# A change to a kernel

A Trainium2 kernel in raw Bass. Each change is traced through the code before it is run; then its result is given, and at the end why.

## The inputs

From the reference program:

~~~python
kernel_name = 'mk_recurrent_d1_jaxref_r8_2b962f'
~~~

The reference program's inputs, by name, type and shape:

~~~text
L0_attn_x: float32 [16, 256, 128]
L0_attn_wq: float32 [32, 4, 4]
L0_attn_wk: float32 [32, 4, 4]
L0_attn_wv: float32 [32, 4, 4]
L0_attn_wi: float32 [4, 384]
L0_attn_bi: float32 [4]
L0_attn_wf: float32 [4, 384]
L0_attn_bf: float32 [4]
L0_attn_ln_w: float32 [128]
L0_ffn_router_w: float32 [128, 8]
L0_ffn_router_b: float32 [8]
L0_ffn_w1: float32 [8, 128, 1024]
L0_ffn_b1: float32 [8, 1024]
L0_ffn_w2: float32 [8, 512, 128]
L0_ffn_b2: float32 [8, 128]
~~~

## The kernel

This version passes the check below. Parts that the changes do not touch are left out, as marked.

~~~python
import itertools
from contextlib import ExitStack
import concourse.bass as bass
from concourse import mybir
F32 = mybir.dt.float32
F32R = mybir.dt.float32r
BF16 = mybir.dt.bfloat16
I32 = mybir.dt.int32
ALU = mybir.AluOpType
ACT = mybir.ActivationFunctionType
AX = mybir.AxisListType
P = 128
def mlstm_moe_block(nc, x, wq, wk, wv, wi, bi, wf, bf, ln_w, router_w, router_b, w1, b1, w2, b2, out):
    B, S, D = x.shape
    NTOK = B * S
    T = NTOK // P
    NH = bi.shape[0]
    DH = D // NH
    DA = DH + 1
    E = w1.shape[0]
    H2 = w1.shape[2]
    HID = H2 // 2
    HC = HID // P
    R = B * NH
    NBLK = T + E - 1
    NX = 4
    CH = 3
    assert NBLK % CH == 0 and S == 2 * P and D == P and R == 64
    NCH = NBLK // CH
    XG = 8
    TG = T // XG
    NV = (T + 2) // 3
    DVE_VL = (3, 5, 7, 8, 10)
    GS = 8
    FORGET = 3
    PICK_BANK = (2, 3, 3, 4)
    PICK_COL = (0, 0, S, 0)
    NBS = B // 4
    RIGHTS = {0: ((1, 2), (1, 3))}
    RIGHTS.update({b: ((2 + (b - 1) // 4, (b - 1) % 4),) for b in range(1, 4 * (NBS - 2) + 1)})
    NEG = -1.0e30
    GROUPS = [(0, 4), (4, 4), (8, 4), (12, 4)]
    NPC = 8
    TP = T // NPC
    NSTEPS = 35
    SMALL = 27
    SQUARES_AT = {1: (0,), 2: (1,), 3: (2, 3), 4: (4,), 5: (5,), 6: (6, 7)}
    STEPS_AT = {2: 1, 3: 1, 4: 2, 5: 1, 6: 2, 7: 1, 8: 5, 9: 5, 10: 5, 11: 4, 12: 2, 13: 2, 14: 2, 15: 2}
    GAMMA_AT = {11: 0, 12: 1, 14: 2, 15: 3}
    LATE = 9
    JL = NBLK - LATE
    CL = JL // CH
    SOLO = 8
    PRODUCTS_AT = {33: (0, 1), 34: (2, 3), 35: (4, 5), 36: (6, 7)}
    ADDS_AT = {37: (5, 6, 7)}
    POOL_ADDS = (0, 1, 2, 3, 4)
    JOINS_AT = {37: (0,), 38: (1, 2), 39: (3, 4), 40: (5, 6, 7, 8)}
    TOKENS_AT = {CH * c + 1: (c,) for c in range(6)}
    TOKENS_AT.update({17: (6, 7), 18: (8,), 20: (9,), 22: (10,), 25: (11,), 28: (12,)})
    GATHERS_AT = {18 + i: (i,) for i in range(LATE)}
    ROWS_AT = {8: (0,), 9: (1, 2, 3)}
    assert JL % CH == 0
    SCAT_AT = [0, 0] + [b for b in range(2, 14) for _ in range(2 if b in (2, 3, 4, 5, 7, 9) else 3)]
    assert len(SCAT_AT) == T
    GT = 8
    EPS_LN = 1e-5
    EPS_N = 1e-8
    NL = E + 2 * NH
    VL = D + NL
    BIG = 3.0e38
    xs_dram = nc.dram_tensor("xs_sorted", (NBLK * P, D), F32).ap()
    y_dram = nc.dram_tensor("y_tokens", (NTOK, D), F32).ap()
    sx_dram = nc.dram_tensor("s_and_x", (NTOK, 2 * D), F32).ap()
    sx_t = sx_dram.rearrange("(b p k) c -> b p k c", p=P, k=2)
    out_rows = out.rearrange("b s d -> (b s) d")
    nrow_dram = nc.dram_tensor("negated_rows", (E, H2), F32).ap()
# ... lines 77 to 81 left out
    with ctx:
        def sb(name, shape, dt=F32):
            return ctx.enter_context(nc.sbuf_tensor(name, shape, dt))
        def sem(name):
            return ctx.enter_context(nc.semaphore(name))
        x_sb = sb("x_sb", [P, T, D])
        xn = sb("xn", [P, T, D])
        xnT = sb("xnT", [P, NTOK])
        u_all = sb("u_all", [P, T, NH, DA])
        w1_sb = sb("w1_sb", [P, E, H2])
        yg = xnT[:, :].rearrange("p (t d) -> p t d", d=D)
        u_flat = u_all[:, :, :, :].rearrange("p t h c -> p (t h c)")
        gx = u_flat[:, 0:LATE * 2 * D].rearrange("p (i c) -> p i c", c=2 * D)
        wc = sb("wc", [P, 3, H2])
        xsT = sb("xsT", [P, 2, D])
        w2_sb = sb("w2_sb", [P, E * HC * D])
        xs_sb = sb("xs_sb", [P, NX, CH, D])
        ident = sb("ident", [P, P])
        ident_bf = sb("ident_bf", [P, P], BF16)
        tril = sb("tril", [P, P], BF16)
        ones_bf = sb("ones_bf", [P, P], BF16)
        zeros = sb("zeros", [P, S])
        block4 = sb("block4", [P, P])
        center = sb("center", [P, NH, DH])
        triones = sb("triones", [P, S])
        maskn = sb("maskn", [P, NH, P], BF16)
# ... lines 108 to 112 left out
        rb_sb = sb("rb_sb", [P, NL])
        gamma = sb("gamma", [P, D])
        b2_sb = sb("b2_sb", [P, E, D])
        stats = sb("stats", [P, T, 6])
        mv = sb("mv", [P, T, 2])
        NR = 64
# ... lines 119 to 145 left out
        past_i = sb("past_i", [P, NBLK], I32)
        idx = sb("idx", [P, NBLK], I32)
        left = sb("left", [P, 4, S], BF16)
        sel = sb("sel", [P, NBS, S], BF16)
        lmask = sb("lmask", [P, 2, 4])
        rmask = sb("rmask", [P, 2, NH])
        right = sb("right", [P, NH, NBS, S], BF16)
        tm = sb("tm", [P, 2, R])
        dm = sb("dm", [P, 2, NH, 3, P])
# ... lines 155 to 157 left out
        spare = sb("spare", [P, 4])
        q_all = x_sb[:, :, :].rearrange("p t d -> p (t d)")
        dflat = dm[:, :, :, :, :].rearrange("p i h m s -> p (i h m s)")
        cflat = cm[:, :, :, :, :].rearrange("p i h m s -> p (i h m s)")
        lgt = cflat[:, 0:T * NL].rearrange("p (t c) -> p t c", c=NL)
        gtok = cflat[:, 512:1152].rearrange("p (n k r) -> p n k r", n=5, r=R)
        f_tok, i_tok, f_abs, f_exp, f_one = [gtok[:, n, :, :] for n in range(5)]
        mm, nrest = [cflat[R:P, 1152 + n * S:1152 + (n + 1) * S] for n in range(2)]
        parts = cflat[:, 2176:2560].bitcast(BF16).rearrange("p (n s) -> p n s", n=3)
        gs, ns = parts[0:R, :, :], parts[R:P, :, :]
        grest = dflat[0:R, 1024:1024 + S]
        fdiff = ffn[R:P, 8 * D:8 * D + S]
        pick = dflat[:, 1536:2304].bitcast(BF16).rearrange("p (j n m) -> p j n m", j=NBS, n=3)
        sq = xn[:, :, :].rearrange("p t (h d) -> p t h d", h=NH)
        ssum, den, rden, coef, nveps, na, nb_, ny, ny2 = [cflat[:, n * T * NH:(n + 1) * T * NH] for n in range(9)]
        lz = cflat[:, 9 * T * NH:9 * T * NH + LATE * D].rearrange("p (i d) -> p i d", d=D)
        ys_sb = ffn[:, 0:2 * CH * D].rearrange("p (i n d) -> p i n d", i=2, n=CH)
        yb = ffn[:, 6 * D:8 * D].rearrange("p (i d) -> p i d", i=2)
        sy = ffn[:, 8 * D:10 * D].rearrange("p (i d) -> p i d", i=2)
        sg = dflat[:, 0:2 * HID].rearrange("p (i c t) -> p i c t", i=2, c=HC)
        uT = dflat[:, 2 * HID:4 * HID].rearrange("p (i c t) -> p i c t", i=2, c=HC)
        last_rows = wc[0:E, 0, :]
        natbd = dflat[:, 0:3 * P].rearrange("p (n m) -> p n m", n=3)
        gates_raw = dflat[0:2 * NH, 3 * P:3 * P + 3 * D]
        head_bank = ctx.enter_context(nc.psum_tensor("head_bank", [P, NH, 512], F32))
        bank = [ctx.enter_context(nc.psum_tensor(f"bank{i}", [P, 512], F32)) for i in (0, 1, 6, 7)]
        bank[2:2] = [head_bank[:, h, :] for h in range(NH)]
        xT_bank = [bank[i] for i in (0, 1, 6, 7)]
        def rows_bank(j):
            return bank[4][:, 0:P] if j >= 2 else bank[7][:, (2 + j) * P:(3 + j) * P]
        s_x = [sem(f"s_x{i}") for i in range(XG)]
        s_small = sem("s_small")
# ... lines 190 to 231 left out
        s_yst = [sem(f"s_yst{i}") for i in range(NX)]
        s_yg = [sem(f"s_yg{i}") for i in range(NPC)]
        s_norm = sem("s_norm")
        s_sy = sem("s_sy")
        s_id = sem("s_id")
        s_fina = sem("s_fina")
        s_sum = sem("s_sum")
        s_sq = sem("s_sq")
        s_prod = sem("s_prod")
        s_out = sem("s_out")
        s_wsmall = sem("s_wsmall")
# ... lines 243 to 282 left out
        s_ut = sem("s_ut")
        s_ute = sem("s_ute")
        s_ind = sem("s_ind")
        s_tri = sem("s_tri")
        s_cnt0 = sem("s_cnt0")
        s_maskc = sem("s_maskc")
        s_lc = sem("s_lc")
        s_uones = sem("s_uones")
        s_xone = sem("s_xone")
        s_xr = sem("s_xr")
        s_gamma = sem("s_gamma")
        s_yz = sem("s_yz")
        s_gm = sem("s_gm")
        s_sx = sem("s_sx")
        s_gx = [sem(f"s_gx{i}") for i in range(LATE)]
        s_late = sem("s_late")
        s_finv = sem("s_finv")
        s_finp = sem("s_finp")
        s_fin = sem("s_fin")
        NSMALL = 7
        block = ctx.enter_context(nc.Block())
        @block.sync
        def _(sp):
            def pairs_of(rows, g):
                return rows[:, g * TP:(g + 1) * TP, :].rearrange("p (b k) d -> p b (k d)", k=2)
            for i in range(XG):
                sp.dma_start(x_sb[:, i * TG:(i + 1) * TG, :], x_t[:, i * TG:(i + 1) * TG, :]).then_inc(s_x[i], 16)
            sp.dma_start(last_rows, w1[:, D - 1, :]).then_inc(s_lr, 16)
            for e in range(E):
                sp.dma_start(w1_sb[:, e, :], w1[e]).then_inc(s_w1, 16)
# ... lines 313 to 318 left out
            sp.dma_start(rows_of_p[:, 0:whole * E * D].rearrange("p (n c) -> p n c", n=whole),
                         blank.unsqueeze(1).to_broadcast([P, whole, E * D])).then_inc(s_fill, 16)
            sp.dma_start(rows_of_p[:, whole * E * D:NBLK * D], blank[:, 0:NBLK * D - whole * E * D]).then_inc(s_fill, 16)
            sp.wait_ge(s_w1, 16 * E)
            sp.dma_start(w1_sb[P - 1:P, :, :], b1.unsqueeze(0)).then_inc(s_b1, 16)
            sp.wait_ge(s_sc, 6)
            sp.dma_start(w2_sb[:, :].rearrange("p (e c d) -> p e c d", e=E, c=HC),
                         w2.rearrange("e (c p) d -> p e c d", p=P)).then_inc(s_w2, 16)
            sp.wait_ge(s_fill, 32)
            sp.dma_start(b2_sb[:, :, :], b2.partition_broadcast(P)).then_inc(s_w2, 16)
            sp.wait_ge(s_zero, 1)
            sp.wait_ge(s_sc, 9)
            sp.dma_start(y_dram.rearrange("(p n) d -> p (n d)", p=P).rearrange("p (m c) -> p m c", c=S),
                         zeros[:, :].unsqueeze(1).to_broadcast([P, T * D // S, S])).then_inc(s_yz, 16)
            def s_rows(g):
                sp.wait_ge(s_gm, g + 1)
                b0, nb = GROUPS[g]
                for b in range(b0, b0 + nb):
                    sp.dma_start(sx_t[b][:, :, 0:D], xn[:, 2 * b:2 * b + 2, :]).then_inc(s_sx, 16)
            sp.wait_ge(s_scat, 16 * T)
            for c in range(NCH):
                if c >= NX:
                    sp.wait_ge(s_xsp, (c - NX + 1) * CH)
                    sp.wait_ge(s_idx, c - NX + 1)
                sp.dma_start(xs_sb[:, c % NX, :, :],
                             xs_dram[c * CH * P:(c + 1) * CH * P, :].rearrange("(n p) d -> p n d", p=P)).then_inc(s_xs[c % NX], 16)
                if c == NX + 1:
                    sp.wait_ge(s_sc, B)
                    for g in range(NPC):
                        sp.dma_start(pairs_of(x_sb, g), x_pairs[:, g * TP // 2:(g + 1) * TP // 2, :]).then_inc(s_xr, 16)
                if c == NX + 3:
                    sp.wait_ge(s_xr, 16 * NPC)
                    for b in range(B):
                        sp.dma_start(sx_t[b][:, :, D:2 * D], x_sb[:, 2 * b:2 * b + 2, :]).then_inc(s_sx, 16)
                for g in ROWS_AT.get(c, ()):
                    s_rows(g)
            for i in range(NX):
                sp.wait_ge(s_yst[i], 16 * CH * len(range(i, CL, NX)))
            for g in range(NPC):
                sp.dma_start(pairs_of(yg, g), y_t[:, g * TP // 2:(g + 1) * TP // 2, :]).then_inc(s_yg[g], 16)
            for g in range(NPC):
                if g in POOL_ADDS:
                    sp.wait_ge(s_finp, POOL_ADDS.index(g) + 1)
                else:
                    sp.wait_ge(s_finv, g + 1 - len([i for i in POOL_ADDS if i < g]))
                sp.dma_start(out_t[:, g * TP // 2:(g + 1) * TP // 2, :], pairs_of(yg, g)).then_inc(s_out, 16)
            sp.wait_ge(s_out, 16 * NPC)
            sp.wait_ge(s_fin, 16 * LATE)
        @block.gpsimd
        def _(pool):
            pool.memset(zeros[:, :], 0.0).then_inc(s_zero, 1)
            pool.memset(ident[:, :], 0.0).then_inc(s_const, 1)
            pool.memset(block4[:, :], 1.0).then_inc(s_const, 1)
            pool.memset(center[:, :, :], -1.0 / DH).then_inc(s_const, 1)
            pool.wait_ge(s_const, 3)
            pool.affine_select(out=ident[:, :], in_=ident[:, :], compare_op=ALU.not_equal, fill=1.0,
                               base=0, pattern=[[-1, P]], channel_multiplier=1).then_inc(s_const, 1)
# ... lines 376 to 378 left out
            pool.affine_select(out=center[:, :, :], in_=center[:, :, :], compare_op=ALU.is_ge, fill=0.0,
                               base=0, pattern=[[-DH, NH], [0, DH]], channel_multiplier=1).then_inc(s_const, 1)
            pool.wait_ge(s_const, 6)
            pool.affine_select(out=b4, in_=b4, compare_op=ALU.is_ge, fill=0.0,
                               base=3, pattern=[[4, P // 4], [0, 4]], channel_multiplier=-1).then_inc(s_const, 1)
            pool.affine_select(out=center[:, :, :], in_=center[:, :, :], compare_op=ALU.is_ge, fill=0.0,
                               base=DH - 1, pattern=[[DH, NH], [0, DH]], channel_multiplier=-1).then_inc(s_const, 1)
            pool.wait_ge(s_const, 8)
            idh = ident[:, :].rearrange("p (h d) -> p h d", h=NH)
            pool.tensor_tensor(center[:, :, :], center[:, :, :], idh, ALU.add).then_inc(s_const, 1)
            pool.wait_ge(s_wsmall, 16 * 6)
            for n in (2, 0, 1):
                pool.tensor_tensor(natbd[:, n, :].rearrange("p (g i) -> p g i", i=4),
                                   block4[:, :].rearrange("p (g i) -> p g i", i=4),
                                   nat[:, n, :].unsqueeze(1).to_broadcast([P, P // 4, 4]), ALU.mult).then_inc(s_nat, 1)
            def normalised(g):
                pool.wait_ge(s_rsq, g + 1)
                for t in (GS * g + 3, GS * g + 6, GS * g + 7):
                    pool.tensor_scalar(xn[:, t, :], x_sb[:, t, :], rstd[:, t:t + 1], nmr[:, t:t + 1],
                                       ALU.mult, ALU.add).then_inc(s_xnp, 1)
            normalised(0)
# ... lines 400 to 430 left out
            pool.wait_ge(s_small, 16 * 4)
            pool.tensor_scalar(gamma[:, :], gamma[:, :], 1.0, None, ALU.add).then_inc(s_gamma, 1)
            last_of_head = gamma[:, :].rearrange("p (h d) -> p h d", h=NH)[:, :, DH - 1:DH]
            pool.wait_ge(s_gamma, 1)
            pool.tensor_scalar(last_of_head, last_of_head, -1.0, None, ALU.mult).then_inc(s_gamma, 1)
            pool.wait_ge(s_nr, 16)
            pool.wait_ge(s_w1, 16 * E)
# ... lines 438 to 440 left out
            pool.wait_ge(s_xT, T // 4)
            pool.iota(xn[:, :, D - 1:D].bitcast(I32), [[P, T], [0, 1]], base=0, channel_multiplier=1).then_inc(s_id, 1)
            pool.wait_ge(s_id, 1)
            pool.wait_ge(s_fill, 32)
            pool.wait_ge(s_pos, 1)
            for t in range(T):
                if SCAT_AT[t] != (SCAT_AT[t - 1] if t else 0):
                    pool.wait_ge(s_sc, SCAT_AT[t])
                pool.indirect_dma_start(xs_dram, bass.IndirectOffsetOnAxis(ap=pos[:, t:t + 1], axis=0),
                                        xn[:, t, :], None).then_inc(s_scat, 16)
            def gather(i):
                pool.wait_ge(s_idx, (JL + i) // CH + 1)
                pool.indirect_dma_start(gx[:, i, :], None, sx_dram, bass.IndirectOffsetOnAxis(ap=idx[:, JL + i:JL + i + 1], axis=0),
                    bounds_check=NTOK - 1, oob_is_err=False).then_inc(s_gx[i], 16)
            def add_x(g):
                ts = slice(g * TP, (g + 1) * TP)
                pool.wait_ge(s_xr, 16 * NPC)
                pool.wait_ge(s_prod, g + 1)
                pool.tensor_tensor(yg[:, ts, :], yg[:, ts, :], x_sb[:, ts, :], ALU.add).then_inc(s_finp, 1)
            def scaled(g):
                ts = slice(GT * g, GT * (g + 1))
                pool.wait_ge(s_gamma, 2)
                pool.wait_ge(s_norm, SMALL + 2 * (g + 1))
                pool.tensor_tensor(xn[:, ts, :], xn[:, ts, :], gamma[:, :].unsqueeze(1).to_broadcast([P, GT, D]), ALU.mult).then_inc(s_gm, 1)
            pool.wait_ge(s_yz, 16)
            for j in range(JL):
                pool.wait_ge(s_ye, j + 1)
                pool.wait_ge(s_idx, j // CH + 1)
                pool.indirect_dma_start(y_dram, bass.IndirectOffsetOnAxis(ap=idx[:, j:j + 1], axis=0),
                    ys_sb[:, j // CH % 2, j % CH, :], None, bounds_check=NTOK - 1, oob_is_err=False).then_inc(s_yst[j // CH % NX], 16)
                if j in GAMMA_AT:
                    scaled(GAMMA_AT[j])
                for i in GATHERS_AT.get(j, ()):
                    pool.wait_ge(s_norm, NSTEPS)
                    pool.wait_ge(s_sx, 16 * 2 * B)
                    gather(i)
            for g in POOL_ADDS:
                add_x(g)
            pool.wait_ge(s_out, 16 * NPC)
            for i in range(LATE):
                pool.wait_ge(s_late, i + 1)
                pool.indirect_dma_start(out_rows, bass.IndirectOffsetOnAxis(ap=idx[:, JL + i:JL + i + 1], axis=0),
                    lz[:, i, :], None, bounds_check=NTOK - 1, oob_is_err=False).then_inc(s_fin, 16)
        @block.scalar
        def _(act):
            act.dma_start(nat[:, 2, :], wv.rearrange("h o i -> (h o) i")).then_inc(s_wsmall, 16)
            act.dma_start(gates_raw[0:NH, :], wf).then_inc(s_wsmall, 16)
            act.dma_start(gates_raw[NH:2 * NH, :], wi).then_inc(s_wsmall, 16)
            act.dma_start(wvl[:, D:D + E], router_w).then_inc(s_wsmall, 16)
            act.dma_start(nat[:, 0, :], wq.rearrange("h o i -> (h o) i")).then_inc(s_wsmall, 16)
            act.dma_start(nat[:, 1, :], wk.rearrange("h o i -> (h o) i")).then_inc(s_wsmall, 16)
            def rsqrt_start(g):
                gt = slice(GS * g, GS * (g + 1))
                act.wait_ge(s_var, g + 1)
                act.activation(ra[:, gt], veps[:, gt], ACT.Sqrt).then_inc(s_y0, 1)
            def normalised(g):
                act.wait_ge(s_rsq, g + 1)
                for t in (GS * g + 1, GS * g + 2, GS * g + 5):
                    act.activation(xn[:, t, :], x_sb[:, t, :], ACT.Identity, scale=rstd[:, t:t + 1],
                                   bias=nmr[:, t:t + 1]).then_inc(s_xna, 1)
            def xT_copy(q):
                act.wait_ge(s_xT, q + 1)
                act.activation(xnT[:, q * 512:(q + 1) * 512], xT_bank[q % 4][:, :], ACT.Copy).then_inc(s_xTe, 1)
            def evac_vl(c):
                n = min(3, T - 3 * c)
                act.wait_ge(s_vl, c + 1)
                src = bank[2 + c % 4][:, 0:n * VL].rearrange("p (t c) -> p t c", c=VL)
                act.activation(lgt[:, 3 * c:3 * c + n, :], src[:, :, D:VL], ACT.Copy)
                act.activation(u_all[:, 3 * c:3 * c + n, :, 1:DH],
                               src[:, :, 0:D].rearrange("p t (h d) -> p t h d", h=NH)[:, :, :, 0:DH - 1], ACT.Copy).then_inc(s_vla, 1)
            act.preload_act_table_set("sqrt_and_others")
            rsqrt_start(0)
            normalised(0)
            for n, v in ((0, router_b), (E, bf), (E + NH, bi)):
                act.dma_start(rb_sb[:, n:n + v.shape[0]], v.partition_broadcast(P)).then_inc(s_small, 16)
            act.dma_start(gamma[:, :], ln_w.partition_broadcast(P)).then_inc(s_small, 16)
            act.wait_ge(s_wT, 1)
            act.activation(wvl[:, 0:D], bank[4][:, P:2 * P], ACT.Copy).then_inc(s_wts, 1)
            act.activation(wvl[:, D + E:VL], bank[4][:, 2 * P:2 * P + 2 * NH], ACT.Copy).then_inc(s_wts, 1)
            act.activation(wqk[:, :], bank[4][:, 0:P], ACT.Copy, scale=float(DH) ** -0.5).then_inc(s_wts, 1)
            rsqrt_start(1)
            xT_copy(0)
# ... lines 523 to 543 left out
            def evac_q(c):
                act.wait_ge(s_q, c + 1)
                act.activation(q_all[:, c * 512:(c + 1) * 512], xT_bank[c % 4][:, :], ACT.Copy).then_inc(s_qe, 1)
# ... lines 547 to 560 left out
            def pick_copy(j, n):
                act.wait_ge(s_picked, j + 1)
                act.activation(sel[:, j:j + n, :].rearrange("p j s -> p (j s)"), bank[2 + j][:, 0:n * S], ACT.Copy).then_inc(s_sel, 1)
            def right_rows(j, h):
                act.activation(right[:, h, j, :], sel[:, j, :], ACT.Identity, scale=rmask[:, 0, h:h + 1],
                               bias=rmask[:, 1, h:h + 1]).then_inc(s_rt, 1)
            pick_copy(0, 1)
# ... lines 568 to 575 left out
            def forget_row():
                act.wait_ge(s_fd, 1)
                act.activation(fdiff, fdiff, ACT.Exp).then_inc(s_flr, 1)
            def decay(b, m):
                act.wait_ge(s_ld, 3 * b + m + 1)
                if b >= 2:
                    act.wait_ge(s_cm, 2 * (b - 1))
                act.activation(dm[:, b % 2, :, m, :], bank[(3 * b + m) % 2][:, :].rearrange("p (h t) -> p h t", h=NH),
                               ACT.Exp).then_inc(s_dm, 1)
            def evac_u(b):
                act.wait_ge(s_ut, b + 1)
                if b >= 1:
                    act.wait_ge(s_o, b)
                act.activation(uTs[:, :], bank[6][:, 0:S], ACT.Copy).then_inc(s_ute, 1)
            def outputs(b):
                act.wait_ge(s_o, b + 1)
                if b == FORGET:
                    act.activation(tm[:, :, :], bank[7][:, 3 * P:3 * P + 2 * R].rearrange("p (k r) -> p k r", k=2), ACT.Copy).then_inc(s_tm, 1)
                act.activation(u_all[:, 2 * b:2 * b + 2, :, 0:DH],
                               bank[7][:, 0:2 * D].rearrange("p (k h d) -> p k h d", k=2, h=NH), ACT.Copy).then_inc(s_oe, 1)
            def copy_w(j):
                e = act.value_load(bexp_i[0:1, j:j + 1], min_val=0, max_val=E - 1)
                if j >= 3:
                    act.wait_ge(s_h, j - 2)
                h0 = 0 if j >= SOLO else HID
                act.activation(wc[:, j % 3, h0:H2], w1_sb[:, bass.ds(e, 1), h0:H2], ACT.Copy).then_inc(s_wc, 1)
            def evac_xs(j):
                act.wait_ge(s_xsp, j + 1)
                if j >= 2:
                    act.wait_ge(s_h, j - 1)
                act.activation(xsT[0:P - 1, j % 2, :], bank[4][0:P - 1, 0:P], ACT.Copy).then_inc(s_xse, 1)
            def first_xs():
                act.wait_ge(s_xone, 1)
                act.wait_ge(s_xsp, 2)
                act.activation(xsT[0:P - 1, :, :].rearrange("p j t -> p (j t)"), bank[7][0:P - 1, 2 * P:4 * P], ACT.Copy).then_inc(s_xse, 2)
            def squares(i):
                ts = slice(4 * i, 4 * i + 4)
                act.wait_ge(s_scat, 16 * T)
                act.wait_ge(s_ut, B)
                act.wait_ge(s_lc, i + 1)
                act.activation(sq[:, ts, :, :], u_all[:, ts, :, 1:DA], ACT.Square).then_inc(s_sq, 1)
            def gate(j):
                act.wait_ge(s_hg, j + 1)
                if j >= 2:
                    act.wait_ge(s_uu, j - 1)
                act.activation(sg[:, j % 2, :, :].rearrange("p c t -> p (c t)"), bank[2 * (j % 2) + 1][:, :],
                               ACT.Sigmoid).then_inc(s_th, 1)
            def sigmoid(j):
                act.wait_ge(s_yb, j + 1)
                if j >= 2:
                    act.wait_ge(s_ye, j - 1)
                act.activation(sy[:, j % 2, :], yb[:, j % 2, :], ACT.Sigmoid).then_inc(s_sy, 1)
# ... lines 628 to 683 left out
        def _(dve):
            chain = [0]
            def link(ins, fill=None):
                chain[0] += 1
                ins.then_inc(s_chain, 1)
                if fill:
                    nxt = next(fill, None)
                    if nxt is not None:
                        chain[0] += 1
                        nxt.then_inc(s_chain, 1)
                dve.wait_ge(s_chain, chain[0])
            def rsqrt_steps(v):
                y, y2 = ny, ny2
                yield dve.tensor_scalar(na.bitcast(I32), v.bitcast(I32), 1, None, ALU.logical_shift_right)
                yield dve.tensor_scalar(y.bitcast(I32), na.bitcast(I32), -1.0, float(0x5F3759DF), ALU.mult, ALU.add)
                for _ in range(3):
                    yield dve.tensor_tensor(na, y, y, ALU.mult)
                    yield dve.scalar_tensor_tensor(nb_, na, -0.5, v, ALU.mult, ALU.mult)
                    yield dve.scalar_tensor_tensor(y2, nb_, 1.5, y, ALU.add, ALU.mult)
                    y, y2 = y2, y
                return y
            def stats_of(g, t0, t1):
                for t in range(GS * g + t0, GS * g + t1):
                    if t % TG == 0:
                        dve.wait_ge(s_x[t // TG], 16)
                    last = dve.bn_stats(stats[:, t, :], x_sb[:, t, :])
                return last
            def variance(g):
                gt = slice(GS * g, GS * (g + 1))
                for t in range(GS * g, GS * (g + 1)):
                    last = dve.bn_aggr(mv[:, t, :], stats[:, t, :])
                link(last)
                dve.tensor_scalar(veps[:, gt], mv[:, gt, 1], EPS_LN, None, ALU.add).then_inc(s_var, 1)
            def newton(g):
                gt = slice(GS * g, GS * (g + 1))
                dve.wait_ge(s_var, g + 1)
                dve.wait_ge(s_y0, g + 1)
                link(dve.reciprocal(ry[:, gt], ra[:, gt]))
                link(dve.tensor_tensor(rb_[:, gt], ry[:, gt], ry[:, gt], ALU.mult))
                link(dve.scalar_tensor_tensor(ry2[:, gt], rb_[:, gt], -0.5, veps[:, gt], ALU.mult, ALU.mult))
                link(dve.scalar_tensor_tensor(rstd[:, gt], ry2[:, gt], 1.5, ry[:, gt], ALU.add, ALU.mult))
                dve.scalar_tensor_tensor(nmr[:, gt], mv[:, gt, 0], -1.0, rstd[:, gt], ALU.mult, ALU.mult).then_inc(s_rsq, 1)
                dve.wait_ge(s_rsq, g + 1)
            def normalised(g):
                for t in (GS * g, GS * g + 4):
                    dve.tensor_scalar(xn[:, t, :], x_sb[:, t, :], rstd[:, t:t + 1], nmr[:, t:t + 1],
                                      ALU.mult, ALU.add).then_inc(s_xn, 1)
            def evac_vl(c):
                n = min(3, T - 3 * c)
                dve.wait_ge(s_vl, c + 1)
                src = bank[2 + c % 4][:, 0:n * VL].rearrange("p (t c) -> p t c", c=VL)
                dve.tensor_copy(lgt[:, 3 * c:3 * c + n, :], src[:, :, D:VL])
                dve.tensor_copy(u_all[:, 3 * c:3 * c + n, :, 1:DH],
                                src[:, :, 0:D].rearrange("p t (h d) -> p t h d", h=NH)[:, :, :, 0:DH - 1]).then_inc(s_vld, 1)
            dve.memset(b2_sb[:, :, :], 0.0).then_inc(s_pz, 1)
            dve.memset(dflat[:, 1536:2304], 0.0).then_inc(s_pz, 1)
# ... lines 740 to 761 left out
            evac_vl(10)
            dve.wait_ge(s_vla, NV - len(DVE_VL))
            dve.wait_ge(s_vld, len(DVE_VL))
            dve.wait_ge(s_small, 16 * 4)
            lv = lgt[:, :, :].rearrange("p (b k) c -> p b k c", k=2)
# ... lines 767 to 772 left out
            def route():
                yield dve.tensor_tensor(lg[:, :, :], lgt[:, :, 0:E], rb_sb[:, 0:E].unsqueeze(1).to_broadcast([P, T, E]), ALU.add)
                yield dve.tensor_reduce(rmax[:, :], lg[:, :, :], AX.X, ALU.max)
                yield dve.tensor_tensor(r1[:, :, :], lg[:, :, :], rmax[:, :].unsqueeze(2).to_broadcast([P, T, E]), ALU.is_equal)
                yield dve.tensor_tensor(lg[:, :, :], r1[:, :, :], desc8[:, :].unsqueeze(1).to_broadcast([P, T, E]), ALU.mult)
                yield dve.tensor_reduce(rmax[:, :], lg[:, :, :], AX.X, ALU.max)
# ... lines 779 to 782 left out
            dve.wait_ge(s_e, 2)
            dve.tensor_scalar(f_one, f_exp, 1.0, None, ALU.add).then_inc(s_e1, 1)
            dve.wait_ge(s_e1, 1)
            link(dve.scalar_tensor_tensor(f_exp, f_one, -1.0, f_exp, ALU.add, ALU.subtract), router)
# ... lines 787 to 794 left out
            dve.wait_ge(s_mm, 1)
            dve.tensor_scalar(ns[:, 0, :], mm, -1.0, None, ALU.mult).then_inc(s_ns, 1)
            dve.wait_ge(s_ns, 1)
            dve.scalar_tensor_tensor(nrest, mm, -1.0, ns[:, 0, :], ALU.mult, ALU.subtract).then_inc(s_nrest, 1)
# ... lines 799 to 807 left out
            dve.tensor_tensor(oh[:, :, :], rmax[:, :].unsqueeze(1).to_broadcast([P, E, T]),
                              desc8[:, :].unsqueeze(2).to_broadcast([P, E, T]), ALU.is_equal).then_inc(s_oh, 1)
            dve.wait_ge(s_oh, 1)
            dve.wait_ge(s_pz, 3)
# ... lines 812 to 827 left out
            link(dve.tensor_scalar(epad_i[:, :], ecount_i[:, :], 7, 7, ALU.logical_shift_right, ALU.logical_shift_left))
            link(dve.tensor_copy(epad[:, :], epad_i[:, :]))
            link(dve.tensor_tensor_scan(eend[:, 1:E + 1], epad[:, :], zeros[:, 0:E], 0.0, ALU.add, ALU.add))
            link(dve.tensor_tensor(edelta[:, :], eend[:, 0:E], upto[:, 0:E], ALU.subtract))
            def positions():
                dve.tensor_tensor(pos3[:, :, :], rank.rearrange("p (e t) -> p e t", e=E),
                                  edelta[:, :].unsqueeze(2).to_broadcast([P, E, T]), ALU.add).then_inc(s_rank, 1)
                dve.wait_ge(s_rank, 1)
                yield dve.tensor_tensor(pos3[:, :, :], pos3[:, :, :], oh[:, :, :], ALU.mult)
                yield dve.tensor_reduce(posf[:, :], pos3[:, :, :].rearrange("p e t -> p t e"), AX.X, ALU.add)
                dve.tensor_copy(pos[:, :], posf[:, :]).then_inc(s_pos, 1)
            def experts_of_blocks():
                yield dve.tensor_tensor(bcmp[:, :, :], blk_start[:, :].unsqueeze(2).to_broadcast([P, NBLK, E]),
                                        eend[:, 1:E + 1].unsqueeze(1).to_broadcast([P, NBLK, E]), ALU.is_ge)
                yield dve.tensor_reduce(bexp[:, :], bcmp[:, :, :], AX.X, ALU.add)
                yield dve.tensor_scalar(bexp[:, :], bexp[:, :], float(E - 1), None, ALU.min)
                dve.tensor_copy(bexp_i[:, :], bexp[:, :]).then_inc(s_bexp, 1)
                yield dve.tensor_tensor(vend[:, :], edelta[:, :], upto[:, 1:E + 1], ALU.add)
                yield dve.tensor_tensor(bcmp[:, :, :], blk_pos[:, :].unsqueeze(2).to_broadcast([P, NBLK, E]),
                                        vend[:, :].unsqueeze(1).to_broadcast([P, NBLK, E]), ALU.is_ge)
                yield dve.tensor_reduce(past[:, :], bcmp[:, :, :], AX.X, ALU.add)
                yield dve.tensor_tensor(past[:, :], past[:, :], bexp[:, :], ALU.subtract)
                yield dve.tensor_scalar(past_i[:, :], past[:, :], float(NTOK), None, ALU.mult)
            def copy_w(j):
                e = dve.value_load(bexp_i[0:1, j:j + 1], min_val=0, max_val=E - 1)
                if j >= 3:
                    dve.wait_ge(s_h, j - 2)
                dve.tensor_copy(wc[:, j % 3, 0:HID], w1_sb[:, bass.ds(e, 1), 0:HID]).then_inc(s_wv, 1)
            def weigh(b):
                dve.wait_ge(s_sc, b + 1)
                if b >= 2:
                    dve.wait_ge(s_ut, b - 1)
                for m0, m1 in ((0, 2), (2, 3)):
                    dve.wait_ge(s_dm, 3 * b + m1)
                    dve.tensor_tensor(cm[:, b % 2, :, m0:m1, :], dm[:, b % 2, :, m0:m1, :],
                                      head_bank[:, :, m0 * P:m1 * P].rearrange("p h (m t) -> p h m t", t=P), ALU.mult).then_inc(s_cm, 1)
            def left_rows(b):
                if b >= 4:
                    dve.wait_ge(s_ld, 3 * (b - 3))
                dve.tensor_scalar(left[:, b % 4, :], sel[:, b // 4, :], lmask[:, 0, b % 4:b % 4 + 1],
                                  lmask[:, 1, b % 4:b % 4 + 1], ALU.mult, ALU.add).then_inc(s_lf, 1)
            def last_columns(b):
                dve.wait_ge(s_oe, b + 2)
                rows = u_all[:, 2 * b:2 * b + 4, :, :]
                dve.tensor_reduce(rows[:, :, :, DH], rows[:, :, :, 1:DH], AX.X, ALU.add).then_inc(s_lc, 1)
            def attention():
                blocks = experts_of_blocks()
                for place in positions():
                    link(place)
                dve.tensor_scalar(left[:, 1, :], sel[:, 0, :], lmask[:, 0, 1:2], lmask[:, 1, 1:2], ALU.mult, ALU.add).then_inc(s_lf1, 1)
                left_rows(2)
                for b in range(B):
# ... lines 880 to 887 left out
                    if 2 <= b < 11:
                        step_of = next(blocks, None)
                        if step_of is not None:
                            link(step_of)
                    if b == B - 4:
                        dve.wait_ge(s_sub, 16 * E)
# ... lines 894 to 898 left out
            def normalise():
                pieces = [slice(4 * i, 4 * i + 4) for i in range(T // 4)]
                cols = [slice(4 * i * NH, (4 * i + 4) * NH) for i in range(T // 4)]
                rs = u_all[:, :, :, 0]
                dve.wait_ge(s_ut, B)
                for i, (ts, cs) in enumerate(zip(pieces, cols)):
                    dve.wait_ge(s_sq, i + 1)
                    yield dve.tensor_reduce(ssum[:, cs], sq[:, ts, :, :], AX.X, ALU.add)
                dve.wait_ge(s_tm, 1)
                d4 = den.rearrange("p (b k h) -> p b k h", k=2, h=NH)
                yield dve.scalar_tensor_tensor(den.rearrange("p (t h) -> p t h", h=NH), rs, -1.0, rs, ALU.mult, ALU.max)
                yield dve.tensor_tensor(d4, d4, tm[:, :, :].rearrange("p k (h b) -> p b k h", h=NH), ALU.max)
                yield dve.tensor_scalar(den, den, EPS_N, None, ALU.add)
                yield dve.reciprocal(rden, den)
                yield dve.scalar_tensor_tensor(ssum, ssum, 1.0 / DH, rden, ALU.mult, ALU.mult)
                yield dve.tensor_tensor(ssum, ssum, rden, ALU.mult)
                yield dve.tensor_scalar(nveps, ssum, EPS_LN, None, ALU.add)
                y = yield from rsqrt_steps(nveps)
                yield dve.tensor_tensor(coef, y, rden, ALU.mult)
                for ts, cs in zip(pieces, cols):
                    yield dve.tensor_tensor(sq[:, ts, :, :], u_all[:, ts, :, 1:DA],
                                            coef[:, cs].rearrange("p (t h) -> p t h", h=NH).unsqueeze(3).to_broadcast([P, 4, NH, DH]),
                                            ALU.mult)
            def step(steps, count=1):
                for _ in range(count):
                    dve.wait_ge(s_norm, norms[0])
                    ins = next(steps, None)
                    if ins is None:
                        return False
                    norms[0] += 1
                    ins.then_inc(s_norm, 1)
                return True
            norms = [0]
            def piece_product(g):
                ts = slice(g * TP, (g + 1) * TP)
                dve.wait_ge(s_yg[g], 16)
                dve.wait_ge(s_gm, len(GROUPS))
                dve.tensor_tensor(yg[:, ts, :], yg[:, ts, :], xn[:, ts, :], ALU.mult).then_inc(s_prod, 1)
            def piece_add(g):
                ts = slice(g * TP, (g + 1) * TP)
                dve.wait_ge(s_xr, 16 * NPC)
                dve.wait_ge(s_prod, g + 1)
                dve.tensor_tensor(yg[:, ts, :], yg[:, ts, :], x_sb[:, ts, :], ALU.add).then_inc(s_finv, 1)
            def join(i):
                dve.wait_ge(s_gx[i], 16)
                dve.wait_ge(s_ye, JL + i + 1)
                link(dve.tensor_tensor(lz[:, i, :], lz[:, i, :], gx[:, i, 0:D], ALU.mult))
                dve.tensor_tensor(lz[:, i, :], lz[:, i, :], gx[:, i, D:2 * D], ALU.add).then_inc(s_late, 1)
            def product(j):
                dve.wait_ge(s_th, j + 1)
                dve.wait_ge(s_h, j + 1)
                if j >= 2:
                    dve.wait_ge(s_yp, j - 1)
                flat = "p c t -> p (c t)"
                dve.tensor_tensor(uT[:, j % 2, :, :].rearrange(flat), bank[2 * (j % 2)][:, :], sg[:, j % 2, :, :].rearrange(flat),
                                  ALU.mult).then_inc(s_uu, 1)
            def add_bias(j):
                e = dve.value_load(bexp_i[0:1, j:j + 1], min_val=0, max_val=E - 1)
                dve.wait_ge(s_yp, j + 1)
                if j >= 2:
                    dve.wait_ge(s_ye, j - 1)
                dve.tensor_tensor(yb[:, j % 2, :].unsqueeze(1), bank[6 + j % 2][:, 0:D].unsqueeze(1), b2_sb[:, bass.ds(e, 1), :], ALU.add).then_inc(s_yb, 1)
            def silu(j):
                dve.wait_ge(s_yb, j + 1)
                dve.wait_ge(s_sy, j + 1)
                c = j // CH - 2
                if c >= 0 and j % CH == 0 and j < JL:
                    dve.wait_ge(s_yst[c % NX], 16 * CH * (c // NX + 1))
                gated = ys_sb[:, (j // CH) % 2, j % CH, :] if j < JL else lz[:, j - JL, :]
                dve.tensor_tensor(gated, sy[:, j % 2, :], yb[:, j % 2, :], ALU.mult).then_inc(s_ye, 1)
            def token_index(c):
                dve.wait_ge(s_xs[c % NX], 16 * (c // NX + 1))
                dve.tensor_tensor(idx[:, CH * c:CH * (c + 1)], xs_sb[:, c % NX, :, D - 1].bitcast(I32), past_i[:, CH * c:CH * (c + 1)],
                                  ALU.bitwise_or).then_inc(s_idx, 1)
            attention()
            dve.wait_ge(s_w2, 32)
            normals = normalise()
            for j in range(NBLK + 2):
                if 2 <= j < NBLK - 1:
                    if j + 1 < SOLO:
                        copy_w(j + 1)
                    step(normals, STEPS_AT.get(j, 0) // 2)
                if j >= NBLK - 1:
                    silu(j - 2)
                if 1 <= j < NBLK:
                    product(j)
                    if j == 1:
                        last_columns(B - 2)
                for c in TOKENS_AT.get(j, ()):
                    token_index(c)
                if 1 <= j <= NBLK:
                    add_bias(j - 1)
                if 2 <= j < NBLK - 1:
                    silu(j - 2)
                    step(normals, STEPS_AT.get(j, 0) - STEPS_AT.get(j, 0) // 2)
                for g in PRODUCTS_AT.get(j, ()):
                    piece_product(g)
                for g in ADDS_AT.get(j, ()):
                    piece_add(g)
                for i in JOINS_AT.get(j, ()):
                    join(i)
        @block.tensor
        def _(pe):
            def keep_warm(n, b):
                for _ in range(n):
                    pe.matmul(bank[b][:, 0:S], zeros[:, 0:P], zeros[:, :], start=True, stop=True)
            def transposes(q):
                if q >= 4:
                    pe.wait_ge(s_xTe, q - 3)
                if q in (2, 4):
                    keep_warm(1, (0, 1, 6, 7)[q % 4])
                pe.wait_ge(s_xn, q + 1)
                pe.wait_ge(s_xna, 3 * (q // 2) + (3 if q % 2 else 2))
                pe.wait_ge(s_xnp, 3 * (q // 2) + (3 if q % 2 else 1))
                for i in range(4):
                    last = pe.transpose(xT_bank[q % 4][:, i * P:(i + 1) * P], xn[:, 4 * q + i, :], ident[:, :])
                last.then_inc(s_xT, 1)
            def vl_free(c):
                if c in DVE_VL:
                    pe.wait_ge(s_vld, DVE_VL.index(c) + 1)
                else:
                    pe.wait_ge(s_vla, c - len([i for i in DVE_VL if i < c]) + 1)
            def values(q):
                pe.wait_ge(s_xTe, q + 1)
                for t in range(4 * q, 4 * q + 4):
                    c = t // 3
                    if t % 3 == 0 and c >= 4:
                        vl_free(c - 4)
                    last = pe.matmul(bank[2 + c % 4][:, t % 3 * VL:(t % 3 + 1) * VL], xnT[:, t * P:(t + 1) * P], wvl[:, :],
                                     start=True, stop=True)
                    if t % 3 == 2 or t == T - 1:
                        last.then_inc(s_vl, 1)
# ... lines 1031 to 1050 left out
            def queries(c):
                if c >= 4:
                    pe.wait_ge(s_qe, c - 3)
                else:
                    pe.wait_ge(s_xTe, T // 4)
                pe.matmul(xT_bank[c % 4][:, :], wqk[:, :], xnT[:, c * 512:(c + 1) * 512], start=True, stop=True).then_inc(s_q, 1)
# ... lines 1057 to 1089 left out
            def rowsT(j):
                if j % CH == 0:
                    pe.wait_ge(s_xs[j // CH % NX], 16 * (j // CH // NX + 1))
                if j >= 3:
                    pe.wait_ge(s_xse, j)
                pe.transpose(rows_bank(j), xs_sb[:, j // CH % NX, j % CH, 0:D], ident[:, :]).then_inc(s_xsp, 1)
            def log_decay(b, m):
                n = 3 * b + m
# ... lines 1098 to 1115 left out
            def scores(b):
                pe.wait_ge(s_qe, b // 2 + 1)
                if b >= 1:
                    pe.wait_ge(s_cm, 2 * b)
                for k in range(2):
                    for h in range(NH):
                        hs = slice(h * DH, (h + 1) * DH)
                        last = pe.matmul(head_bank[:, h, 2 * k * P:(2 + k) * P], xnT[hs, b * S + k * P:b * S + (k + 1) * P],
                                         q_all[hs, b * S + k * P:(b + 1) * S], start=True, stop=True)
                last.then_inc(s_sc, 1)
            def values_sum(b):
                if b >= 1:
                    pe.wait_ge(s_ute, b)
                else:
                    pe.wait_ge(s_qe, 7)
                for k in range(2):
                    pe.wait_ge(s_cm, 2 * b + k + 1)
                    for h in range(NH):
                        last = pe.matmul(bank[6][h * DH:(h + 1) * DH, k * P:S], u_all[:, 2 * b + k, h, 0:DH],
                                         cm[:, b % 2, h, 2 * k:2 + k, :].rearrange("p m t -> p (m t)"),
                                         start=(k == 0), stop=(k == 1))
                last.then_inc(s_ut, 1)
# ... lines 1138 to 1163 left out
            def down(j, e):
                pe.wait_ge(s_uu, j + 1)
                if j >= 2:
                    pe.wait_ge(s_yb, j - 1)
                for c in range(HC):
                    last = pe.matmul(bank[6 + j % 2][:, 0:D], uT[:, j % 2, c, :], w2_sb[:, bass.ds(e * (HC * D) + c * D, D)],
                                     start=(c == 0), stop=(c == HC - 1))
                last.then_inc(s_yp, 1)
# ... lines 1172 to 1222 left out
_INS = ["L0_attn_x", "L0_attn_wq", "L0_attn_wk", "L0_attn_wv", "L0_attn_wi", "L0_attn_bi", "L0_attn_wf", "L0_attn_bf",
        "L0_attn_ln_w", "L0_ffn_router_w", "L0_ffn_router_b", "L0_ffn_w1", "L0_ffn_b1", "L0_ffn_w2", "L0_ffn_b2"]
def kernel(**inputs):
# ... lines 1226 to 1231 left out
    for name in _INS:
        a = _np.ascontiguousarray(inputs[name])
        arrays[f"in_{name}"] = a
        args.append(nc.dram_tensor(f"in_{name}", a.shape, _mybir.dt.from_np(a.dtype), kind="ExternalInput").ap())
    shape = tuple(inputs["L0_attn_x"].shape)
    out = nc.dram_tensor("out_x", shape, _mybir.dt.float32, kind="ExternalOutput").ap()
# ... lines 1238 to 1241 left out
~~~

## The check

Each version is built for the chip and then run in the instruction-level simulator with its race detector on. The run must end, and the outputs must be finite and agree with the reference within bounds. A version can fail by a data race, a semaphore race, a deadlock, NaN or inf, wrong values, a read of memory that it has not written, or a refusal by the build. The simulator fills memory that was never written with NaN and refuses most reads of bytes that still belong to an earlier tile.

## Change 1, to the kernel above

~~~diff
--- before.py
+++ after.py
@@ -42,23 +42,22 @@
     GROUPS = [(0, 4), (4, 4), (8, 4), (12, 4)]
     NPC = 8
     TP = T // NPC
-    NSTEPS = 35
-    SMALL = 27
+    NSTEPS = 43
+    SMALL = 35
     SQUARES_AT = {1: (0,), 2: (1,), 3: (2, 3), 4: (4,), 5: (5,), 6: (6, 7)}
-    STEPS_AT = {2: 1, 3: 1, 4: 2, 5: 1, 6: 2, 7: 1, 8: 5, 9: 5, 10: 5, 11: 4, 12: 2, 13: 2, 14: 2, 15: 2}
-    GAMMA_AT = {11: 0, 12: 1, 14: 2, 15: 3}
-    LATE = 9
+    STEPS_AT = {2: 1, 3: 1, 4: 2, 5: 1, 6: 2, 7: 1, 8: 5, 9: 5, 10: 5, 11: 4}
+    STEPS_AT.update({j: 2 for j in range(12, 20)})
+    LATE = 18
     JL = NBLK - LATE
     CL = JL // CH
     SOLO = 8
-    PRODUCTS_AT = {33: (0, 1), 34: (2, 3), 35: (4, 5), 36: (6, 7)}
-    ADDS_AT = {37: (5, 6, 7)}
-    POOL_ADDS = (0, 1, 2, 3, 4)
-    JOINS_AT = {37: (0,), 38: (1, 2), 39: (3, 4), 40: (5, 6, 7, 8)}
+    PRODUCTS_AT = {25: (0,), 26: (1, 2), 27: (3, 4), 28: (5, 6, 7)}
+    ADDS_AT = {27: (0,), 29: (1, 2, 3), 30: (4, 5, 6), 31: (7,)}
+    JOINS_AT = {32 + i: (2 * i, 2 * i + 1) for i in range(9)}
     TOKENS_AT = {CH * c + 1: (c,) for c in range(6)}
-    TOKENS_AT.update({17: (6, 7), 18: (8,), 20: (9,), 22: (10,), 25: (11,), 28: (12,)})
-    GATHERS_AT = {18 + i: (i,) for i in range(LATE)}
-    ROWS_AT = {8: (0,), 9: (1, 2, 3)}
+    TOKENS_AT.update({17: (6, 7), 18: (8,), 20: (9,), 23: (10,), 26: (11,), 28: (12,)})
+    GATHERS_AT = {18: (0,), 19: (1,)}
+    ROWS_AT = {9: (0, 1, 2, 3)}
     assert JL % CH == 0
     SCAT_AT = [0, 0] + [b for b in range(2, 14) for _ in range(2 if b in (2, 3, 4, 5, 7, 9) else 3)]
     assert len(SCAT_AT) == T
@@ -91,7 +90,7 @@
         w1_sb = sb("w1_sb", [P, E, H2])
         yg = xnT[:, :].rearrange("p (t d) -> p t d", d=D)
         u_flat = u_all[:, :, :, :].rearrange("p t h c -> p (t h c)")
-        gx = u_flat[:, 0:LATE * 2 * D].rearrange("p (i c) -> p i c", c=2 * D)
+        n_u = T * NH * DA // (2 * D)
         wc = sb("wc", [P, 3, H2])
         xsT = sb("xsT", [P, 2, D])
         w2_sb = sb("w2_sb", [P, E * HC * D])
@@ -170,7 +169,14 @@
         pick = dflat[:, 1536:2304].bitcast(BF16).rearrange("p (j n m) -> p j n m", j=NBS, n=3)
         sq = xn[:, :, :].rearrange("p t (h d) -> p t h d", h=NH)
         ssum, den, rden, coef, nveps, na, nb_, ny, ny2 = [cflat[:, n * T * NH:(n + 1) * T * NH] for n in range(9)]
-        lz = cflat[:, 9 * T * NH:9 * T * NH + LATE * D].rearrange("p (i d) -> p i d", d=D)
+        c_free = 9 * T * NH
+        r_flat = right[:, :, :, :].rearrange("p h j s -> p (h j s)").bitcast(F32)
+        gx = [u_flat[:, i * 2 * D:(i + 1) * 2 * D] if i < n_u else cflat[:, c_free + (i - n_u) * 2 * D:c_free + (i - n_u + 1) * 2 * D]
+              for i in range(LATE)]
+        c_free += (LATE - n_u) * 2 * D
+        n_r = NH * NBS * S // 2 // D
+        lz = [r_flat[:, i * D:(i + 1) * D] if i < n_r else cflat[:, c_free + (i - n_r) * D:c_free + (i - n_r + 1) * D]
+              for i in range(LATE)]
         ys_sb = ffn[:, 0:2 * CH * D].rearrange("p (i n d) -> p i n d", i=2, n=CH)
         yb = ffn[:, 6 * D:8 * D].rearrange("p (i d) -> p i d", i=2)
         sy = ffn[:, 8 * D:10 * D].rearrange("p (i d) -> p i d", i=2)
@@ -292,12 +298,10 @@
         s_xr = sem("s_xr")
         s_gamma = sem("s_gamma")
         s_yz = sem("s_yz")
-        s_gm = sem("s_gm")
         s_sx = sem("s_sx")
         s_gx = [sem(f"s_gx{i}") for i in range(LATE)]
         s_late = sem("s_late")
         s_finv = sem("s_finv")
-        s_finp = sem("s_finp")
         s_fin = sem("s_fin")
         NSMALL = 7
         block = ctx.enter_context(nc.Block())
@@ -331,7 +335,7 @@
             sp.dma_start(y_dram.rearrange("(p n) d -> p (n d)", p=P).rearrange("p (m c) -> p m c", c=S),
                          zeros[:, :].unsqueeze(1).to_broadcast([P, T * D // S, S])).then_inc(s_yz, 16)
             def s_rows(g):
-                sp.wait_ge(s_gm, g + 1)
+                sp.wait_ge(s_norm, SMALL + 2 * (g + 1))
                 b0, nb = GROUPS[g]
                 for b in range(b0, b0 + nb):
                     sp.dma_start(sx_t[b][:, :, 0:D], xn[:, 2 * b:2 * b + 2, :]).then_inc(s_sx, 16)
@@ -357,10 +361,7 @@
             for g in range(NPC):
                 sp.dma_start(pairs_of(yg, g), y_t[:, g * TP // 2:(g + 1) * TP // 2, :]).then_inc(s_yg[g], 16)
             for g in range(NPC):
-                if g in POOL_ADDS:
-                    sp.wait_ge(s_finp, POOL_ADDS.index(g) + 1)
-                else:
-                    sp.wait_ge(s_finv, g + 1 - len([i for i in POOL_ADDS if i < g]))
+                sp.wait_ge(s_finv, g + 1)
                 sp.dma_start(out_t[:, g * TP // 2:(g + 1) * TP // 2, :], pairs_of(yg, g)).then_inc(s_out, 16)
             sp.wait_ge(s_out, 16 * NPC)
             sp.wait_ge(s_fin, 16 * LATE)
@@ -450,37 +451,29 @@
                                         xn[:, t, :], None).then_inc(s_scat, 16)
             def gather(i):
                 pool.wait_ge(s_idx, (JL + i) // CH + 1)
-                pool.indirect_dma_start(gx[:, i, :], None, sx_dram, bass.IndirectOffsetOnAxis(ap=idx[:, JL + i:JL + i + 1], axis=0),
+                pool.indirect_dma_start(gx[i], None, sx_dram, bass.IndirectOffsetOnAxis(ap=idx[:, JL + i:JL + i + 1], axis=0),
                     bounds_check=NTOK - 1, oob_is_err=False).then_inc(s_gx[i], 16)
-            def add_x(g):
-                ts = slice(g * TP, (g + 1) * TP)
-                pool.wait_ge(s_xr, 16 * NPC)
-                pool.wait_ge(s_prod, g + 1)
-                pool.tensor_tensor(yg[:, ts, :], yg[:, ts, :], x_sb[:, ts, :], ALU.add).then_inc(s_finp, 1)
-            def scaled(g):
-                ts = slice(GT * g, GT * (g + 1))
-                pool.wait_ge(s_gamma, 2)
-                pool.wait_ge(s_norm, SMALL + 2 * (g + 1))
-                pool.tensor_tensor(xn[:, ts, :], xn[:, ts, :], gamma[:, :].unsqueeze(1).to_broadcast([P, GT, D]), ALU.mult).then_inc(s_gm, 1)
+            pool.drain()
             pool.wait_ge(s_yz, 16)
             for j in range(JL):
+                if j in (6, 12):
+                    pool.drain()
                 pool.wait_ge(s_ye, j + 1)
                 pool.wait_ge(s_idx, j // CH + 1)
                 pool.indirect_dma_start(y_dram, bass.IndirectOffsetOnAxis(ap=idx[:, j:j + 1], axis=0),
                     ys_sb[:, j // CH % 2, j % CH, :], None, bounds_check=NTOK - 1, oob_is_err=False).then_inc(s_yst[j // CH % NX], 16)
-                if j in GAMMA_AT:
-                    scaled(GAMMA_AT[j])
                 for i in GATHERS_AT.get(j, ()):
                     pool.wait_ge(s_norm, NSTEPS)
                     pool.wait_ge(s_sx, 16 * 2 * B)
                     gather(i)
-            for g in POOL_ADDS:
-                add_x(g)
+            for i in range(2, LATE):
+                gather(i)
+            pool.drain()
             pool.wait_ge(s_out, 16 * NPC)
             for i in range(LATE):
                 pool.wait_ge(s_late, i + 1)
                 pool.indirect_dma_start(out_rows, bass.IndirectOffsetOnAxis(ap=idx[:, JL + i:JL + i + 1], axis=0),
-                    lz[:, i, :], None, bounds_check=NTOK - 1, oob_is_err=False).then_inc(s_fin, 16)
+                    lz[i], None, bounds_check=NTOK - 1, oob_is_err=False).then_inc(s_fin, 16)
         @block.scalar
         def _(act):
             act.dma_start(nat[:, 2, :], wv.rearrange("h o i -> (h o) i")).then_inc(s_wsmall, 16)
@@ -919,6 +912,11 @@
                     yield dve.tensor_tensor(sq[:, ts, :, :], u_all[:, ts, :, 1:DA],
                                             coef[:, cs].rearrange("p (t h) -> p t h", h=NH).unsqueeze(3).to_broadcast([P, 4, NH, DH]),
                                             ALU.mult)
+                dve.wait_ge(s_gamma, 2)
+                for ts in pieces:
+                    yield dve.tensor_tensor(sq[:, ts, :, :], sq[:, ts, :, :],
+                                            gamma[:, :].rearrange("p (h d) -> p h d", h=NH).unsqueeze(1).to_broadcast([P, 4, NH, DH]),
+                                            ALU.mult)
             def step(steps, count=1):
                 for _ in range(count):
                     dve.wait_ge(s_norm, norms[0])
@@ -932,7 +930,7 @@
             def piece_product(g):
                 ts = slice(g * TP, (g + 1) * TP)
                 dve.wait_ge(s_yg[g], 16)
-                dve.wait_ge(s_gm, len(GROUPS))
+                dve.wait_ge(s_norm, NSTEPS)
                 dve.tensor_tensor(yg[:, ts, :], yg[:, ts, :], xn[:, ts, :], ALU.mult).then_inc(s_prod, 1)
             def piece_add(g):
                 ts = slice(g * TP, (g + 1) * TP)
@@ -942,8 +940,8 @@
             def join(i):
                 dve.wait_ge(s_gx[i], 16)
                 dve.wait_ge(s_ye, JL + i + 1)
-                link(dve.tensor_tensor(lz[:, i, :], lz[:, i, :], gx[:, i, 0:D], ALU.mult))
-                dve.tensor_tensor(lz[:, i, :], lz[:, i, :], gx[:, i, D:2 * D], ALU.add).then_inc(s_late, 1)
+                link(dve.tensor_tensor(lz[i], lz[i], gx[i][:, 0:D], ALU.mult))
+                dve.tensor_tensor(lz[i], lz[i], gx[i][:, D:2 * D], ALU.add).then_inc(s_late, 1)
             def product(j):
                 dve.wait_ge(s_th, j + 1)
                 dve.wait_ge(s_h, j + 1)
@@ -964,7 +962,7 @@
                 c = j // CH - 2
                 if c >= 0 and j % CH == 0 and j < JL:
                     dve.wait_ge(s_yst[c % NX], 16 * CH * (c // NX + 1))
-                gated = ys_sb[:, (j // CH) % 2, j % CH, :] if j < JL else lz[:, j - JL, :]
+                gated = ys_sb[:, (j // CH) % 2, j % CH, :] if j < JL else lz[j - JL]
                 dve.tensor_tensor(gated, sy[:, j % 2, :], yb[:, j % 2, :], ALU.mult).then_inc(s_ye, 1)
             def token_index(c):
                 dve.wait_ge(s_xs[c % NX], 16 * (c // NX + 1))
~~~

### Trace

1. Hunks in order.
   - Constants: NSTEPS 43, SMALL 35, LATE 18, and new tables for steps, products, adds, joins, tokens, gathers and rows. The Pool adds and gamma tables go.
   - `gx` and `lz` become lists over `u_all`, `right` and `cm`.
   - `s_gm` and `s_finp` go; `s_gx` grows to 18.
   - SP: `s_rows` waits `s_norm`; output stores wait only `s_finv`.
   - Pool: `add_x` and `scaled` go, drains are added, 16 gathers follow the scatter loop.
   - DVE: eight gamma multiplies join `normalise`; `piece_product` waits `s_norm`; `join` and `silu` use the lists.

2. Sizes. R = 64 and NH = 4 (`head_bank` fills four banks, `bank` totals eight) give B = 16, T = 32, DH = 32, DA = 33. The tables fit E = 8: NBLK = 39, NCH = 13. JL goes 30 to 21 and CL 10 to 7; 21 % 3 = 0 satisfies the assert.

3. Step counts. `normalise` yields 8 reductions, 3 for den, 1 reciprocal, 2 on ssum, 1 nveps, 2 + 9 in `rsqrt_steps`, 1 coef: 27. Then 8 products reach 35 = SMALL, and 8 gamma multiplies reach 43 = NSTEPS. STEPS_AT sums 1+1+2+1+2+1+5+5+5+4 = 27, plus 8 trips of 2 = 43, ending at j = 19. Group g holds 8 tiles, two pieces, so SMALL + 2(g+1) is 37, 39, 41, 43. These agree.

4. Is gamma ready when DVE reads it? Pool adds 1 (`s_gamma` 1), waits 1, negates the last columns (`s_gamma` 2). DVE's `dve.wait_ge(s_gamma, 2)` runs when the 36th step is pulled. Pool's preamble does not need DVE's block loop, so no cycle. The broadcast shape [P,4,NH,DH] matches `sq`. `step` waits `s_norm` at `norms[0]` before every instruction, so the in-place multiply sees its piece finished.

5. Addresses. n_u = 32·4·33 // 256 = 16; gx[0..15] cover u_flat 0–4095 of 4224. gx[16], gx[17] take cflat 1152–1407 and 1408–1663. Then c_free = 1664. n_r = 4·4·256/2/128 = 16; lz[0..15] cover all 2048 fp32 words of `right`. lz[16], lz[17] take cflat 1664–1791 and 1792–1919. The nine normalise scratch slices end at 1152. No pair overlaps; the old views already reached cflat 2560. The comprehension for `gx` runs before `c_free` moves.

6. Can a gather into `u_all` or `cm` meet an old reader? `gather(0)` follows `pool.wait_ge(s_norm, NSTEPS)`. Step 43 comes after DVE read `u_all` (products end at 35) and after ACT squares through `s_sq`. `dve.wait_ge(s_ut, B)` covers PE's reads of both `u_all` and `cm`. Later gathers follow on the same issuing queue. Skipped out-of-bound rows leave old values in gx: `weigh` wrote every word of both `cm` buffers, and the `u_all` columns were written too, so no unwritten bytes are read.

7. Can `silu(21)` at DVE j = 23, writing lz[0] over `right`, meet PE's decay matmuls? The body of `log_decay` is left out. ACT's `decay` waits `s_ld` to 3b+m+1, raises `s_dm`, and DVE's `weigh` waits `s_dm` 3b+m1, 48 for b = 15. Thus the last log-decay output is complete before DVE leaves attention. ACT's `right_rows` writes come before PE's use of them through `s_rt`.

8. Scatter accounting. Pool scatters j = 0..20, chunks 0..6. SP waits counts len(range(i,7,4)) = 2, 2, 2, 1, i.e. 96, 96, 96, 48; Pool gives chunks {0,4}, {1,5}, {2,6}, {3}. `silu` at j = 6 waits slot 0 at 48; chunk 4 needs `s_ye` 13, after DVE passed that wait, so it cannot meet it early. At j = 18, c = 4 waits slot 0 at 96. From 21 the target is lz, with no ys slot.

9. SP order, hang question. At c = 9 SP issues the chunk load, then waits `s_norm` 43, which DVE meets at j = 19. DVE through j = 20 needs chunks up to 9 only (token 8 at 18, token 9 at 20). Chunk 10 is wanted at token j = 23 and by PE's block 30. SP's c = 12 load waits `s_idx` 9 (j = 18) and `s_xsp` 27, transposition of block 26.

10. DVE j = 25 stops in `piece_product(0)` for `s_yg[0]`, behind that c = 12 load and the scatters. Scatter 20 needs `s_ye` 21, silu(20) at j = 22. Before stopping, DVE has done product(25), add_bias(24) and silu(23). Block 26's transposition needs `s_xse` 26, already required by hidden(25), whose result product(25) used; down(25), if ahead of it, has `s_uu` 26. The exact PE order is left out, but no printed dependence of that transposition requires a later DVE trip.

11. Pool at j = 18: scatter needs silu(18) at DVE j = 20; gather(0) then needs `s_sx` 512. Its x half is sent at c = 7 and its s half at c = 9 after `s_norm` 43. Both are reachable. The final gather i = 17 needs `s_idx` 38//3+1 = 13, token 12 at j = 28, before any join at 32. Token order 0..12 is kept, so the `s_idx` counts hold.

12. Output path. Products run 0, 1–2, 3–4, 5–7 at 25–28 and adds 0, 1–3, 4–6, 7 at 27, 29, 30, 31, each after its product; `s_finv` is therefore in g order as SP expects. x is covered by `s_xr` 128. Late row scatters still wait `s_out` 128, so the stores to `out` land first.

13. Joins: j = 32+i takes 2i and 2i+1. At j = 40, items 16 and 17 need `s_ye` 38 and 39; silu(38) runs first in that trip. At 39, items 14, 15 need 36, 37, given by silu(37). `link` orders multiply and add; Pool waits `s_late` i+1; SP ends on `s_fin` 288.

14. Drains only make Pool wait for its own earlier work, which has already had its waits satisfied. The Trainium skill states that drain waits for the engine to go idle; nothing behind a drain feeds its predecessors. Semaphores rise by seven net; declared lines and lists total roughly 150, against the 256 on the core, of which some are reserved.

15. Operand legality: lz in `right` is a bf16 row viewed as fp32, written by DVE in SBUF with 4-byte steps. Each gather target is a contiguous 256-word row per partition.

16. Weighing. No fault survived. The riskiest access is lz over `right`, closed by the `s_ld` → `s_dm` → `weigh` chain; next is SP holding at c = 9 for `s_norm` 43, closed by tokens 8 and 9 needing only loaded chunks. The forecast is a pass, with the unseen PE loop order as the residual doubt.

Verdict before the run: it passes the check (chance of passing: 83 in 100).

### Result

The version passed the check. It also gave the right result on a Trainium2 chip.

## Why change 1 passed

A near version read memory that it had not written, or went out of bounds:

~~~text
RuntimeError: Attempt to read data for sbuf tensor idx (id: 62) accessed memory that's uninitialized
~~~

From that version to this one:

~~~diff
--- before.py
+++ after.py
@@ -56,5 +56,5 @@
     JOINS_AT = {32 + i: (2 * i, 2 * i + 1) for i in range(9)}
     TOKENS_AT = {CH * c + 1: (c,) for c in range(6)}
-    TOKENS_AT.update({16: (6,), 17: (7,), 18: (8,), 20: (9,), 23: (10,), 26: (11,), 28: (12,)})
+    TOKENS_AT.update({17: (6, 7), 18: (8,), 20: (9,), 23: (10,), 26: (11,), 28: (12,)})
     GATHERS_AT = {18: (0,), 19: (1,)}
     ROWS_AT = {9: (0, 1, 2, 3)}
~~~

The place that could most easily break is the table of index writes. `token_index(c)` fills `idx` columns 3c to 3c+2 and adds 1 to `s_idx`, which only counts: Pool's `pool.wait_ge(s_idx, j // CH + 1)` cannot tell which chunk was written. Coverage needs every c from 0 to 12 once, in order.

The first line, `{CH * c + 1: (c,) for c in range(6)}`, puts chunk 5 at key 16. The tested version's update begins `{17: (6, 7), 18: (8,), ...`, leaving key 16 alone, so the calls run 0 to 12.

The near version's `16: (6,)` replaces `16: (5,)`, since a Python dict update overwrites a key. Chunk 5 is never called and columns 15 to 17 stay unwritten. Chunk 6, at j = 16, makes the sixth increment, which meets the wait of Pool's scatter 15 (15 // 3 + 1 = 6). That scatter reads `idx[:, 15:16]`. The message names `idx` as uninitialised; scatter 15 is the likely reader, as the message gives no instruction.

The deciding rule, that a count stands for a chunk only if none is skipped, comes from the code; the refusal of unwritten bytes comes from the message. The passing run and the chip run are reported; scatter 15 as the reader is traced, not run.

The trace in hindsight. The forecast was right. One detail is false by the code: step 13 says that the counts 36 and 37 needed at j = 39 are "given by silu(37)". `silu(j)` raises `s_ye` to j + 1, so silu(35) and silu(36) give them, at j = 37 and 38; silu(37) raises it to 38. The waits are met all the same. Step 11 touched the deciding point with "Token order 0..12 is kept, so the `s_idx` counts hold", which is true, but it did not work out the keys: chunk 5 sits at 16, the update starts at 17, so none is overwritten.

Step 10 rests on the left-out PE order and `hidden`, step 7 on left-out parts of `log_decay` and `attention`, and step 14's "roughly 150" on unseen declarations. The pass shows no hang, no refusal by the build and no reported race in this build and run, which settles the doubt over PE order there.

To carry over. When a change edits a schedule dict built by a comprehension and then `update`, list the final keys and check that no entry is overwritten, above all where a counting semaphore stands for which columns have been written.
